# Phase A schedule rework: projection matmul and copy one slot earlier, variance-chain tail and logits scaling moved within the Vector stream

A Trainium2 kernel in raw Bass, reviewed for correctness before it was run.

## The reference

~~~python
import numpy as np
import jax
import jax.numpy as jnp
def _softmax(x, axis=-1):
    return jax.nn.softmax(x, axis=axis)
def _gelu(x):
    return jax.nn.gelu(x, approximate=True)
def _silu(x):
    return jax.nn.silu(x)
def _sigmoid(x):
    return jax.nn.sigmoid(x)
def _layernorm(x, axis=-1, eps=1e-05):
    m = jnp.mean(x, axis=axis, keepdims=True)
    v = jnp.var(x, axis=axis, keepdims=True)
    return (x - m) / jnp.sqrt(v + eps)
def _scatter_add(tgt, idx, src, axis=0):
    return tgt.at[idx].add(src)
def _segment_sum(src, seg, n):
    return jax.ops.segment_sum(src, seg, n)
kernel_name = 'mk_adj_ffn_d1_adj_r2_3ca6a2'
def setup_inputs(seed: int=0):
    np.random.seed(seed)
    _w = jnp.asarray
    def _rec_inputs():
        import jax
        import jax.numpy as jnp
        _gk = jax.random.key(seed)
        x = -0.0002928 + 1 * jax.random.normal(jax.random.fold_in(_gk, 1), (128, 128, 128), jnp.float32)
        _a = jax.random.bernoulli(jax.random.fold_in(_gk, 2), 0.125, (128, 128))
        adj = _a.astype(jnp.int32)
        return (x, adj)
    x, adj = _rec_inputs()
    def _L0_gnn_setup():
        import jax, jax.numpy as jnp
        import numpy as np
        LEAKY_ALPHA = 0.2
        key = jax.random.key(seed)
        k1, k2, k3, k4 = jax.random.split(key, 4)
        B, N, Fin, Fout = (8, 1024, 128, 128)
        h = jax.random.normal(k1, (B, N, Fin), dtype=jnp.float32)
        adj = jax.random.randint(k2, (N, N), 0, 2, dtype=jnp.int32)
        W = jax.random.normal(k3, (Fin, Fout), dtype=jnp.float32) * (1.414 * (6.0 / (Fin + Fout)) ** 0.5)
        a = jax.random.normal(k4, (2 * Fout, 1), dtype=jnp.float32) * (1.414 * (6.0 / (2 * Fout + 1)) ** 0.5)
        return {'h': h, 'adj': adj, 'W': W, 'a': a}
    _L0_gnn_all = _L0_gnn_setup()
    _L0_gnn_in = {k: v for k, v in _L0_gnn_all.items() if k in ('W', 'a')}
    del _L0_gnn_all
    def _L0_ffn_setup():
        import jax, jax.numpy as jnp
        import numpy as np
        TOP_K = 2
        LN_EPS = 1e-05
        key = jax.random.key(seed)
        ks = jax.random.split(key, 8)
        B, S, D, E, H = (16, 512, 128, 8, 512)
        x = jax.random.normal(ks[0], (B, S, D), dtype=jnp.float32)
        Wr = jax.random.normal(ks[1], (D, E), dtype=jnp.float32) * 0.1
        br = jnp.zeros((E,), dtype=jnp.float32)
        ln_g = jnp.ones((E, D), dtype=jnp.float32)
        ln_b = jnp.zeros((E, D), dtype=jnp.float32)
        W1 = jax.random.normal(ks[2], (E, D, H), dtype=jnp.float32) * (1.0 / np.sqrt(D))
        b1 = jnp.zeros((E, H), dtype=jnp.float32)
        W2 = jax.random.normal(ks[3], (E, H, D), dtype=jnp.float32) * (1.0 / np.sqrt(H))
        b2 = jnp.zeros((E, D), dtype=jnp.float32)
        return {'x': x, 'Wr': Wr, 'br': br, 'ln_g': ln_g, 'ln_b': ln_b, 'W1': W1, 'b1': b1, 'W2': W2, 'b2': b2}
    _L0_ffn_all = _L0_ffn_setup()
    _L0_ffn_in = {k: v for k, v in _L0_ffn_all.items() if k in ('Wr', 'br', 'ln_g', 'ln_b', 'W1', 'b1', 'W2', 'b2')}
    del _L0_ffn_all
    return {'x': x, 'adj': adj, 'L0_gnn_W': _L0_gnn_in['W'], 'L0_gnn_a': _L0_gnn_in['a'], 'L0_ffn_Wr': _L0_ffn_in['Wr'], 'L0_ffn_br': _L0_ffn_in['br'], 'L0_ffn_ln_g': _L0_ffn_in['ln_g'], 'L0_ffn_ln_b': _L0_ffn_in['ln_b'], 'L0_ffn_W1': _L0_ffn_in['W1'], 'L0_ffn_b1': _L0_ffn_in['b1'], 'L0_ffn_W2': _L0_ffn_in['W2'], 'L0_ffn_b2': _L0_ffn_in['b2']}
def reference(x, adj, L0_gnn_W, L0_gnn_a, L0_ffn_Wr, L0_ffn_br, L0_ffn_ln_g, L0_ffn_ln_b, L0_ffn_W1, L0_ffn_b1, L0_ffn_W2, L0_ffn_b2):
    import jax
    import jax.numpy as jnp
    def _L0_gnn_ref(h, adj, W, a):
        import jax, jax.numpy as jnp
        import numpy as np
        LEAKY_ALPHA = 0.2
        Fout = W.shape[1]
        Wh = jnp.einsum('bnf,fo->bno', h, W)
        a1 = a[:Fout, 0]
        a2 = a[Fout:, 0]
        s_i = Wh @ a1
        s_j = Wh @ a2
        e = jax.nn.leaky_relu(s_i[:, :, None] + s_j[:, None, :], negative_slope=LEAKY_ALPHA)
        N = Wh.shape[1]
        mask = (adj > 0) | jnp.eye(N, dtype=bool)
        e = jnp.where(mask[None, :, :], e, -jnp.inf)
        attention = jax.nn.softmax(e, axis=-1)
        attention = jnp.nan_to_num(attention, nan=0.0)
        h_prime = jnp.einsum('bij,bjo->bio', attention, Wh)
        return jax.nn.elu(h_prime)
    def _L0_ffn_ref(x, Wr, br, ln_g, ln_b, W1, b1, W2, b2):
        import jax, jax.numpy as jnp
        import numpy as np
        TOP_K = 2
        LN_EPS = 1e-05
        B, S, D = x.shape
        N = B * S
        xt = x.reshape(N, D)
        logits = xt @ Wr + br
        probs = jax.nn.softmax(logits, axis=-1)
        top_p, top_idx = jax.lax.top_k(probs, TOP_K)
        weights = top_p / top_p.sum(axis=-1, keepdims=True)
        mu = xt.mean(axis=-1, keepdims=True)
        var = ((xt - mu) ** 2).mean(axis=-1, keepdims=True)
        xn = (xt - mu) * jax.lax.rsqrt(var + LN_EPS)
        xe = xn[None, :, :] * ln_g[:, None, :] + ln_b[:, None, :]
        h = jax.nn.gelu(jnp.einsum('end,edh->enh', xe, W1) + b1[:, None, :], approximate=False)
        y = jnp.einsum('enh,ehd->end', h, W2) + b2[:, None, :]
        y_tok = jnp.transpose(y, (1, 0, 2))
        sel = jnp.take_along_axis(y_tok, top_idx[:, :, None], axis=1)
        out = (weights[:, :, None] * sel).sum(axis=1)
        return out.reshape(B, S, D)
    x = x + _L0_gnn_ref(_layernorm(x, axis=-1), adj, L0_gnn_W, L0_gnn_a)
    x = x + _L0_ffn_ref(_layernorm(x, axis=-1), L0_ffn_Wr, L0_ffn_br, L0_ffn_ln_g, L0_ffn_ln_b, L0_ffn_W1, L0_ffn_b1, L0_ffn_W2, L0_ffn_b2)
    return x
_drawn_inputs = setup_inputs
def setup_inputs(seed=0):
    import zlib
    import numpy as np
    out = dict(_drawn_inputs(seed))
    spreads = {'L0_ffn_br': (0.0, 0.1),
     'L0_ffn_ln_g': (1.0, 0.2),
     'L0_ffn_ln_b': (0.0, 0.286),
     'L0_ffn_b1': (0.0, 0.288),
     'L0_ffn_b2': (0.0, 0.1)}
    factors = {}
    for name, (base, spread) in spreads.items():
        noise = np.random.default_rng([zlib.crc32(name.encode()), seed]).standard_normal(out[name].shape)
        drawn = base * np.exp(spread * noise) if base else spread * noise
        out[name] = jnp.asarray(drawn.astype(out[name].dtype))
    for name, factor in factors.items():
        out[name] = (out[name] * factor).astype(out[name].dtype)
    return out
~~~

## The kernel before

This version passed the check below.

Parts that the change does not touch are left out, as marked.

~~~python
import concourse.bass as bass
from concourse import mybir
from contextlib import ExitStack
F32 = mybir.dt.float32
F16 = mybir.dt.float16
BF16 = mybir.dt.bfloat16
I32 = mybir.dt.int32
ALU = mybir.AluOpType
ACT = mybir.ActivationFunctionType
AXX = mybir.AxisListType.X
B, N, D = 128, 128, 128
E, H = 8, 512
HC = H // 128
GB = 4
NG = B // GB
CB = 8
BLK = 4 * GB
PAIRS = 2 * B * N
TP = 512
TC = TP // 128
NT = PAIRS // TP + E
RB, YB = 4, 2
CAP = B * N + TP
META = 4
ROW = D + META
EPS = 1e-5
ROUTE = 19
SLOPE = 0.2
GUESS = float(0x5f3759df)
NEG = -1e30
WS = 64.0
def program(nc, x, adj, W, a, Wr, br, ln_g, ln_b, W1, b1, W2, b2, out):
    ctx = ExitStack()
    with ctx:
        def sb(name, shape, dt=F32):
            return ctx.enter_context(nc.sbuf_tensor(name, shape, dt))
        def sem(name):
            return ctx.enter_context(nc.semaphore(name))
        rows_d = nc.dram_tensor("rows_d", [E * CAP + TP, ROW], I32).ap()
        y_d = nc.dram_tensor("y_d", [PAIRS, D], F32).ap()
        ps = ctx.enter_context(nc.psum_tensor("ps", [128, 8, 512], F32))
# ... lines 42 to 226 left out
        s_y_in = [sem(f"s_y_in{n}") for n in range(2)]
        def since(n, first):
            return not isinstance(n, int) or n >= first
        class Chain:
            def __init__(self, eng, sem, base, steps):
                self.eng, self.sem, self.base, self.steps, self.n = eng, sem, base, steps, 0
            def __call__(self, ins):
                self.step(ins)
                self.wait()
            def step(self, ins):
                self.n += 1
                ins.then_inc(self.sem, 1)
            def wait(self):
                self.eng.wait_ge(self.sem, self.base + self.n)
            def end(self):
                assert self.n == self.steps, self.n
        def group(g):
            return not isinstance(g, int) or 0 <= g < NG
        def of(g, b=None):
            return bass.ds(g * GB, GB) if b is None else bass.ds(g * GB + b, 1)
        def x1_of(g, b):
            return x1[:, of(g, b), :].rearrange("p a d -> p (a d)")
        LOOP_A = 8
        TURNS_A = (NG - 4 - LOOP_A) // 4
        def phase_a(eng, slot):
# ... lines 252 to 256 left out
            for s in range(LOOP_A + 4 * TURNS_A, NG + 5):
                slot(s, s % 4, (s - 5) // 4)
        def routes(s, k):
            return k == 1 and not (isinstance(s, int) and s < 5)
        FIRST_B = RB
        TURNS_B = (NT - FIRST_B - 2) // RB
# ... lines 263 to 290 left out
        def _(sp):
# ... lines 292 to 306 left out
            for n in range(2 * E):
                if n >= 1:
                    sp.wait_ge(s_w_staged, 16 * n)
                if n >= 2:
                    sp.wait_ge(s_w_lo, n - 1)
                if n >= 2 and n % 2 == 0:
                    sp.wait_ge(s_b1_mm, n // 2)
                if n % 2 == 0:
# ... lines 315 to 367 left out
        def _(pool):
# ... lines 369 to 383 left out
            def slot(s, k, j):
                g = s - 5
                if group(g):
                    pool.wait_ge(s_xn_lo, g + 1)
                    pool.wait_ge(s_rows, g + 1)
                    pool.nop(nofuse=True)
                    for n in range(2 * GB):
                        pool.indirect_dma_start(
                            rows_d[:, :], bass.IndirectOffsetOnAxis(ap=idx[:, (k + 3) % 4, n:n + 1], axis=0),
                            row_out[:, (k + 3) % 4, n % GB, :], None).then_inc(s_scat[(k + 3) % 4], 16)
            phase_a(pool, slot)
            def slot_b(s, k):
                if tile(s) and not (isinstance(s, int) and s < 0):
                    pool.wait_ge(s_yw, s + 1)
                    pool.nop(nofuse=True)
                    for c in range(TC):
                        pool.indirect_dma_start(
                            y_d[:, :],
                            bass.IndirectOffsetOnAxis(ap=y_idx[:, k, c:c + 1], axis=0),
                            yw[:, k % YB, c, :], None, bounds_check=PAIRS - 1,
                            oob_is_err=False).then_inc(s_y_out[k % YB], 16)
            phase_b(pool, slot_b)
        @block.scalar
        def _(act):
            def slot(s, k, j):
                if isinstance(s, int) and 0 <= s + 3 < E:
                    e = s + 3
                    act.wait_ge(s_cols, 2)
# ... lines 412 to 417 left out
                if group(g):
                    act.wait_ge(s_nmx, g + 1)
                    for b in range(GB):
                        last = act.activation(p[:, q, b, :], p[:, q, b, :], ACT.Exp, bias=nmx[:, q, b:b + 1],
                                              accum_out=sm[:, q, b:b + 1])
                    last.then_inc(s_p, 1)
                g, q = s, k % 2
                if group(g):
                    act.wait_ge(s_hp, g + 1)
                    act.activation(ex[:, q, :, :], hp[:, q, :, :], ACT.Exp).then_inc(s_ex, 1)
                g, q = s - 2, k % 2
                if group(g):
                    act.wait_ge(s_scales, g + 1)
                    if since(g, 2):
                        act.wait_ge(s_xT_ps, g - 1)
                        act.wait_ge(s_xn_lo, g - 1)
                    act.nop(nofuse=True)
                    for b in range(GB):
                        last = act.activation(xn[:, q, b, :], x1_of(g, b), ACT.Identity, bias=nbias2[:, q, b:b + 1],
                                              scale=rtot[:, q, b:b + 1])
                    last.then_inc(s_xn, 1)
                g, q = s + 2, k % 2
                if group(g):
                    act.wait_ge(s_wh_ps, g + 1)
                    if since(g, 2):
                        act.wait_ge(s_att_ps, g - 1)
                    act.copy(wh[:, q, :, :], ps_wh).then_inc(s_wh, 1)
                g, q = s + 2, k % 2
                if group(g):
                    act.wait_ge(s_s_ps, g + 1)
                    if since(g, 2):
                        act.wait_ge(s_leaky, g - 1)
                    act.activation(e_sc[:, q, :, :], ps_s, ACT.Relu, scale=SLOPE - 1.0).then_inc(s_relu, 1)
                g, q = s + 1, (k + 1) % 2
                if group(g):
                    act.wait_ge(s_pT_ps, g + 1)
                    if since(g, 2):
                        act.wait_ge(s_att_ps, g - 1)
                    act.copy(pT[:, q, :, :], ps_pT).then_inc(s_pT, 1)
                g, q = s - 2, k % 2
                if group(g):
                    act.wait_ge(s_xT_ps, g + 1)
                    if since(g, 2):
                        act.wait_ge(s_l_ps, g - 1)
                    act.copy(xnT[:, q, :, :], ps_xT).then_inc(s_xT, 1)
                g, q = s + 3, (k + 3) % 2
                if group(g):
                    act.wait_ge(s_nbias1, g + 1)
                    if since(g, 2):
                        act.wait_ge(s_hT_ps, g - 1)
                    act.nop(nofuse=True)
                    for b in range(GB):
                        last = act.activation(h[:, q, b, :], x1_of(g, b), ACT.Identity, bias=nbias1[:, q, b:b + 1],
                                              scale=rinv[:, q, b:b + 1])
                    last.then_inc(s_h, 1)
                if routes(s, k):
                    act.wait_ge(s_gap, j + 1)
                    act.activation(egap[:, :], gap[:, :], ACT.Exp).then_inc(s_egap, 1)
                g, q = s + 3, (k + 3) % 2
                if group(g):
                    act.wait_ge(s_hT_ps, g + 1)
                    if since(g, 2):
                        act.wait_ge(s_s_ps, g - 1)
                    act.copy(hT[:, q, :, :], ps_hT).then_inc(s_hT, 1)
            phase_a(act, slot)
            act.wait_ge(s_tab, 1)
            def slot_b(s, k):
                t, q = s + 2, k % 2
                if tile(t):
                    act.wait_ge(s_rT_ps, t + 1)
                    if since(t, 2):
                        act.wait_ge(s_up_ps, 2 * t - 2)
                    act.copy(rT[:, q, :], ps_rT(q)).then_inc(s_rT, 1)
                t, q = s + 1, (k + 1) % 2
                if tile(t):
                    e = act.value_load(tabs[0:1, bass.ds(t + NT, 1)], min_val=0, max_val=E - 1)
                    if since(t, 2):
                        act.wait_ge(s_hid_lo, 2 * t - 2)
                    for half in range(2):
                        act.wait_ge(s_up_ps, 2 * t + (half + 1))
                        act.nop(nofuse=True)
                        for c in range(half * HC // 2, (half + 1) * HC // 2):
                            last = act.activation(hid(q)[:, c, :], ps_up[:, c, :], ACT.Gelu,
# ... lines 501 to 503 left out
                if tile(t):
                    act.wait_ge(s_down_ps, t + 1)
                    act.wait_ge(s_sel, 3 * t + 3)
                    r = k % YB
                    if since(t, YB):
                        act.wait_ge(s_y_out[r], (t - r) * (16 * TC // YB))
                    for c in range(TC):
# ... lines 511 to 515 left out
        def _(dve):
            def spread(ap, shape, dim):
                return ap.unsqueeze(dim).to_broadcast(shape)
            dve.wait_ge(s_const, 16)
# ... lines 520 to 524 left out
            prep = Chain(dve, s_prep, 1, 4)
            prep(dve.tensor_scalar(mask_bias[:, :], adj_i[:, :], 0.0, None, ALU.is_gt))
            prep(dve.tensor_tensor(mask_bias[:, :], mask_bias[:, :], ident[:, :], ALU.max))
            prep(dve.tensor_scalar(mask_bias[:, :], mask_bias[:, :], 1.0, -NEG, ALU.subtract, ALU.mult))
            dve.tensor_copy(ident_b[:, :], ident[:, :])
            prep(dve.tensor_copy(mask_b[:, :], mask_bias[:, :]))
            prep.end()
            dve.memset(veps[:, :, :], 1.0).then_inc(s_veps_set, 1)
            dve.tensor_scalar(b2_h[:, :], b2_f[:, :], WS, None, ALU.mult).then_inc(s_b2_parts, 1)
            dve.wait_ge(s_b2_parts, 1)
            dve.scalar_tensor_tensor(b2_l[:, :], b2_f[:, :], WS, b2_h[:, :], ALU.mult, ALU.subtract).then_inc(s_b2_parts, 1)
            dve.wait_ge(s_cols_T, 1)
            dve.tensor_copy(cols[:, 0:50], ps[:, 0, 0:50]).then_inc(s_cols, 1)
            dve.wait_ge(s_cols, 1)
            dve.tensor_scalar(g_ws[:, :], cols[:, 32:40], WS, None, ALU.mult).then_inc(s_cols, 1)
            dve.wait_ge(s_wT_T, 1)
            dve.tensor_copy(w_gnnT[:, :], ps[:, 1, 0:128]).then_inc(s_wT, 1)
# ... lines 542 to 547 left out
            def stats(g, q, st, s_stats):
                dve.nop(nofuse=True)
                for b in range(GB):
                    last = dve.bn_stats(st[:, q, b, :], x1_of(g, b))
                last.then_inc(s_stats, 1)
            def mean_variance(g, q, st, mv, s_stats, s_aggr):
                dve.wait_ge(s_stats, g + 1)
                dve.nop(nofuse=True)
                for b in range(GB):
                    last = dve.bn_aggr(mv[:, q, b, :], st[:, q, b, :])
                last.then_inc(s_aggr, 1)
            ALLE = [128, BLK, E]
            def picks(j, c):
                dve.wait_ge(s_l, j * 4 + 4)
                c(dve.tensor_tensor(lg[:, :, :], lg[:, :, :], spread(br_rep[:, :], ALLE, 1), ALU.add))
                for src, top, oh, n in ((lg, top1, oh1, 0), (lg2, top2, oh2, 1)):
                    c(dve.tensor_reduce(top[:, :], src[:, :, :], AXX, ALU.max))
                    c(dve.tensor_tensor(eq[:, :, :], src[:, :, :], spread(top[:, :], ALLE, 2), ALU.is_equal))
                    c(dve.tensor_tensor(eq[:, :, :], eq[:, :, :], spread(rev[:, :], ALLE, 1), ALU.mult))
                    c(dve.tensor_reduce(pick[:, n, :], eq[:, :, :], AXX, ALU.max))
                    c(dve.tensor_tensor(oh[:, :, :], spread(pick[:, n, :], ALLE, 2), spread(rev[:, :], ALLE, 1),
                                        ALU.is_equal))
                    if n == 0:
                        c(dve.scalar_tensor_tensor(lg2[:, :, :], oh1[:, :, :], -3e38, lg[:, :, :], ALU.mult, ALU.add))
                        dve.tensor_copy(seen_b[:, :], seen[:, :]).then_inc(s_seen, 1)
                dve.tensor_tensor(both[:, :, :], oh1[:, :, :], oh2[:, :, :], ALU.add).then_inc(s_both, 1)
                dve.tensor_tensor(gap[:, :], top2[:, :], top1[:, :], ALU.subtract).then_inc(s_gap, 1)
            def places(j, c, k, ids_of):
                dve.wait_ge(s_both, j + 1)
                c(dve.tensor_reduce(blk_sum[:, :], both[:, :, :].rearrange("p b e -> p e b"), AXX, ALU.add))
                dve.tensor_tensor(seen[:, :], seen[:, :], blk_sum[:, :], ALU.add)
                dve.wait_ge(s_egap, j + 1)
                c(dve.tensor_scalar(den[:, :], egap[:, :], 1.0, None, ALU.add))
                c(dve.reciprocal(den[:, :], den[:, :]))
                c(dve.tensor_scalar(den[:, :], den[:, :], 1.0 / WS, None, ALU.mult))
                c(dve.tensor_tensor(meta[:, :, 3], den[:, :], egap[:, :], ALU.mult))
                dve.tensor_tensor(meta[:, :, 2], den[:, :], meta[:, :, 3], ALU.subtract)
                dve.tensor_copy(meta[:, :, 1], pick[:, 0, :])
                dve.tensor_copy(meta[:, :, 0], ids[:, ids_of])
                dve.wait_ge(s_rank_ps, j + 1)
                c(dve.tensor_tensor(rk[:, :, :], ps_r, spread(ecap[:, :], ALLE, 1), ALU.add))
                dve.tensor_tensor(eq[:, :, :], rk[:, :, :], oh1[:, :, :], ALU.mult)
                c(dve.tensor_tensor(lg2[:, :, :], rk[:, :, :], oh2[:, :, :], ALU.mult))
                dve.tensor_reduce(pos[:, 0, :], eq[:, :, :], AXX, ALU.add)
                dve.tensor_reduce(pos[:, 1, :], lg2[:, :, :], AXX, ALU.add).then_inc(s_pos, 1)
            def rows(k):
                dve.tensor_copy(row_out[:, k, :, D:ROW].bitcast(F32), meta[:, k * GB:(k + 1) * GB, :])
                dve.tensor_copy(idx[:, k, :].rearrange("p (n b) -> p n b", n=2),
                                pos[:, :, k * GB:(k + 1) * GB]).then_inc(s_rows, 1)
            def slot(s, k, j):
                if isinstance(s, int) and 0 <= s + 3 < E:
                    e = s + 3
                    v = slice(e * H, (e + 1) * H)
                    dve.wait_ge(s_w_hi, 2 * e + 1)
                    dve.scalar_tensor_tensor(w1l[:, v], w_stage[:, 0, :], g_ws[:, e:e + 1], w1h[:, v],
                                             ALU.mult, ALU.subtract).then_inc(s_w_lo, 1)
                    dve.wait_ge(s_w_hi, 2 * e + 2)
                    dve.scalar_tensor_tensor(w2l[:, v], w_stage[:, 1, :], WS, w2h[:, v],
                                             ALU.mult, ALU.subtract).then_inc(s_w_lo, 1)
                    if e == E - 1:
                        dve.wait_ge(s_b1_mm, E)
                        dve.tensor_tensor(b1c[:, :], ps[:, 7, 0:E * HC], cols[:, 0:E * HC], ALU.add).then_inc(s_b1c, 1)
                q, q1 = k % 2, (k + 1) % 2
                if group(s - 5) and k != 1:
                    rows((k + 3) % 4)
                roots = group(s + 3) or group(s - 1)
                v = veps[:, q1, :]
                if roots:
                    r = Chain(dve, s_root, (s + 3) * 9, 9)
                if group(s):
                    dve.wait_ge(s_p, s + 1)
                    dve.reciprocal(rsm[:, q, :], sm[:, q, :]).then_inc(s_rsm, 1)
                if roots:
                    if group(s + 3):
                        dve.wait_ge(s_veps1, s + 4)
                    if group(s - 1):
                        dve.wait_ge(s_vqe, s)
                    r.step(dve.tensor_scalar(half_bits[:, :], v.bitcast(I32), 1, None, ALU.logical_shift_right))
                if group(s + 1):
                    dve.wait_ge(s_relu, s + 2)
                    if since(s, 1):
                        dve.wait_ge(s_pT_ps, s)
                    dve.tensor_tensor(p[:, q1, :, :], ps_s, e_sc[:, q1, :, :], ALU.add).then_inc(s_leaky, 1)
                if roots:
                    r.wait()
                    r.step(dve.tensor_scalar(guess[:, :].bitcast(I32), half_bits[:, :], -1.0, GUESS, ALU.mult, ALU.add))
                if group(s + 1):
                    dve.wait_ge(s_leaky, s + 2)
                    dve.tensor_reduce(nmx[:, q1, :], p[:, q1, :, :], AXX, ALU.max, negate=True).then_inc(s_nmx, 1)
                if roots:
                    r.wait()
                    r.step(dve.tensor_tensor(root[:, :], guess[:, :], guess[:, :], ALU.mult))
                if group(s):
                    dve.wait_ge(s_rsm, s + 1)
                    dve.wait_ge(s_att_ps, s + 1)
                    dve.tensor_tensor(hp[:, q, :, :], ps_att, spread(rsm[:, q, :], [128, GB, D], 2),
                                      ALU.mult).then_inc(s_hp, 1)
                if roots:
                    r.wait()
                    r.step(dve.scalar_tensor_tensor(root[:, :], root[:, :], -0.1875, v, ALU.mult, ALU.mult))
                if group(s + 4):
                    dve.wait_ge(s_x_in, (s + 4 - q) * 8 + 16)
                    stats(s + 4, q, st1, s_stats1)
                if roots:
                    r.wait()
                    r.step(dve.scalar_tensor_tensor(root[:, :], root[:, :], 0.5625, guess[:, :], ALU.add, ALU.mult))
                g, kg = s - 3, (k + 1) % 4
                if group(g):
                    dve.wait_ge(s_xn, g + 1)
                    if since(g, 4):
                        dve.wait_ge(s_scat[kg], (g - kg) * 32)
                    hi, lo = (row_out[:, kg, :, n * D // 2:(n + 1) * D // 2].bitcast(F16) for n in range(2))
                    dve.tensor_copy(hi, xn[:, q1, :, :]).then_inc(s_xn_hi, 1)
                if roots:
                    r.wait()
                    r.step(dve.tensor_tensor(guess[:, :], root[:, :], root[:, :], ALU.mult))
                if group(s):
                    dve.wait_ge(s_ex, s + 1)
                    dve.scalar_tensor_tensor(x1[:, of(s), :], ex[:, q, :, :], 1.0, x1[:, of(s), :],
                                             ALU.min, ALU.add).then_inc(s_elu, 1)
                if group(g):
                    dve.wait_ge(s_xn_hi, g + 1)
                    dve.tensor_tensor(lo, xn[:, q1, :, :], hi, ALU.subtract).then_inc(s_xn_lo, 1)
                if roots:
                    r.wait()
                    r.step(dve.scalar_tensor_tensor(ratio[:, :], guess[:, :], 64 / 9, v, ALU.mult, ALU.mult))
                if group(s + 4):
                    mean_variance(s + 4, q, st1, mv1, s_stats1, s_aggr1)
                if roots:
                    r.wait()
                    r.step(dve.scalar_tensor_tensor(guess[:, :], ratio[:, :], -10 / 3, ratio[:, :], ALU.add, ALU.mult))
                if group(s):
                    dve.wait_ge(s_elu, s + 1)
                    dve.scalar_tensor_tensor(x1[:, of(s), :], hp[:, q, :, :], 0.0, x1[:, of(s), :],
                                             ALU.max, ALU.add).then_inc(s_x1, 1)
                if roots:
                    r.wait()
                    r.step(dve.scalar_tensor_tensor(rinv[:, q1, :], guess[:, :], 5.0, root[:, :], ALU.add, ALU.mult))
                if group(s + 4):
                    dve.wait_ge(s_aggr1, s + 5)
                    dve.tensor_scalar(veps[:, q, 0:GB], mv1[:, q, :, 1], EPS, None, ALU.add).then_inc(s_veps1, 1)
                if roots:
                    r.wait()
                    r.end()
                if group(s + 3):
                    dve.scalar_tensor_tensor(nbias1[:, q1, :], mv1[:, q1, :, 0], -1.0, rinv[:, q1, 0:GB],
                                             ALU.mult, ALU.mult).then_inc(s_nbias1, 1)
                if group(s - 1):
                    dve.tensor_tensor(rtot[:, q1, :], rinv[:, q1, GB:2 * GB], rinv[:, q1, 2 * GB:], ALU.mult).then_inc(s_rtot, 1)
                    dve.tensor_tensor(unsc[:, q1, :], veps[:, q1, 2 * GB:], rinv[:, q1, 2 * GB:], ALU.mult)
                if group(s):
                    dve.wait_ge(s_x1, s + 1)
                    stats(s, q, st2, s_stats2)
                if group(s - 1):
                    dve.wait_ge(s_rtot, s)
                    dve.scalar_tensor_tensor(nbias2[:, q1, :], mv2[:, q1, :, 0], -1.0, rtot[:, q1, :],
                                             ALU.mult, ALU.mult).then_inc(s_scales, 1)
                if group(s):
                    mean_variance(s, q, st2, mv2, s_stats2, s_aggr2)
                if group(s - 2):
                    dve.wait_ge(s_l_ps, s - 1)
                    dve.tensor_tensor(lg[:, (k + 2) % 4 * GB:((k + 2) % 4 + 1) * GB, :], ps_l,
                                      spread(unsc[:, q, :], [128, GB, E], 2), ALU.mult).then_inc(s_l, 1)
                if routes(s, k):
                    c = Chain(dve, s_route, j * ROUTE, ROUTE)
                    picks(j, c)
                if group(s):
                    dve.wait_ge(s_aggr2, s + 1)
                    dve.tensor_scalar(veps[:, q, GB:2 * GB], mv2[:, q, :, 1], EPS, None, ALU.add).then_inc(s_veps2, 1)
                if group(s):
                    dve.wait_ge(s_veps2, s + 1)
                    dve.reciprocal(rec2[:, q, :], veps[:, q, GB:2 * GB]).then_inc(s_rec2, 1)
                if routes(s, k):
                    places(j, c, k, bass.ds(j * BLK, BLK))
                    c.end()
                if group(s):
                    dve.wait_ge(s_rec2, s + 1)
                    dve.tensor_tensor(veps[:, q, 2 * GB:], rec2[:, q, :], mv2[:, q, :, 1], ALU.mult).then_inc(s_vq, 1)
                if group(s - 5) and k == 1:
                    dve.wait_ge(s_pos, j + 1)
                    rows((k + 3) % 4)
                if group(s):
                    dve.wait_ge(s_vq, s + 1)
                    dve.tensor_scalar(veps[:, q, 2 * GB:], veps[:, q, 2 * GB:], EPS, None, ALU.add).then_inc(s_vqe, 1)
            phase_a(dve, slot)
            c = Chain(dve, s_tab_chain, 0, 33)
            c(dve.tensor_copy(seen_b[:, :], seen[:, :]))
            dve.wait_ge(s_cnt_ps, 1)
            dve.memset(t0[:, 0:1], 0.0)
            dve.tensor_copy(tabs[:, 2 * NT:], ps[0:1, 7, 0:E])
            c(dve.tensor_scalar(til_i[:, :], ps[:, 7, 0:E], TP - 1.0, None, ALU.add))
            c(dve.tensor_scalar(til_i[:, :], til_i[:, :], TP.bit_length() - 1, None, ALU.logical_shift_right))
            c(dve.tensor_copy(til[:, :], til_i[:, :]))
            c(dve.tensor_tensor_scan(t0[:, 1:], til[:, :], zero8[:, :], 0.0, ALU.add, ALU.add))
            c(dve.tensor_scalar(jump[:, :], til[:, :], -float(TP), float(CAP), ALU.mult, ALU.add))
            c(dve.memset(ef[:, :], 0.0))
            c(dve.tensor_scalar(rf[:, :], tile_no[:, :], float(TP), None, ALU.mult))
            for e in range(1, E):
                c(dve.tensor_scalar(past[:, :], tile_no[:, :], t0[:, e:e + 1], None, ALU.is_ge))
                c(dve.tensor_tensor(ef[:, :], ef[:, :], past[:, :], ALU.add))
                c(dve.scalar_tensor_tensor(rf[:, :], past[:, :], jump[:, e - 1:e], rf[:, :], ALU.mult, ALU.add))
            c(dve.tensor_scalar(past[:, :], tile_no[:, :], t0[:, E:E + 1], None, ALU.is_lt))
            c(dve.scalar_tensor_tensor(rf[:, :], rf[:, :], -float(E * CAP), past[:, :], ALU.add, ALU.mult))
            c(dve.tensor_scalar(tabs[:, 0:NT], rf[0:1, :], float(E * CAP), None, ALU.add))
            c(dve.tensor_scalar(code[:, :], ef[:, :], -1.0, float(E), ALU.mult, ALU.add))
            c.end()
            dve.tensor_copy(tabs[:, NT:2 * NT], ef[0:1, :]).then_inc(s_tab, 1)
            def slot_b(s, k):
                t, q, kr = s + 1, (k + 1) % 2, (k + 1) % RB
                if tile(t):
                    meta_in = row_in[:, kr, :, D:ROW].bitcast(F32)
                    dve.wait_ge(s_rT_ps, t + 1)
                    if since(t, RB):
                        dve.wait_ge(s_y_out[kr % YB], (t - kr) * (16 * TC // YB) + (kr // YB + 1 - RB // YB) * 16 * TC)
                    dve.nop(nofuse=True)
                    dve.tensor_scalar(is_first[:, :], meta_in[:, :, 1], code[:, bass.ds(t, 1)], None,
                                      ALU.is_equal).then_inc(s_sel, 1)
                    dve.wait_ge(s_sel, 3 * t + 1)
# ... lines 766 to 769 left out
                if tile(t):
                    if since(t, 2):
                        dve.wait_ge(s_down_ps, t - 1)
                    for half in range(2):
# ... lines 774 to 789 left out
        def _(pe):
            pe.wait_ge(s_const, 16)
            pe.wait_ge(s_w_rows, 16 * 9)
            pe.transpose(ps[:, 0, 0:50], small_rows[0:50, :], ident[0:50, 0:50]).then_inc(s_cols_T, 1)
            pe.transpose(ps[:, 1, 0:128], w_gnn[:, :], ident[:, :]).then_inc(s_wT_T, 1)
            pe.wait_ge(s_cols, 1)
            pe.wait_ge(s_wT, 1)
            pe.matmul(ps[:, 2, 0:2], w_gnnT[:, :], cols[:, 48:50], start=True, stop=True)
            pe.matmul(ps[:, 2, 2:2 + E], ones_row[:, :], br_row[:, :], start=True, stop=True).then_inc(s_wa_mm, 1)
            pe.wait_ge(s_reps, 1)
            def transposes(dst, src, q):
                for b in range(GB):
                    last = pe.transpose(dst[:, b, :], src[:, q, b, :], ident[:, :])
                return last
            def slot(s, k, j):
                if isinstance(s, int) and 0 <= s + 3 < E:
                    e = s + 3
                    pe.wait_ge(s_w_staged, 16 * (2 * e + 1))
                    for c in range(HC):
                        last = pe.matmul(ps[:, 7, e * HC + c:e * HC + c + 1], w_stage[:, 0, c * 128:(c + 1) * 128],
                                         cols[:, 40 + e:41 + e], start=True, stop=True)
                    last.then_inc(s_b1_mm, 1)
                g, q = s + 2, k % 2
                if group(g):
                    pe.wait_ge(s_hT, g + 1)
                    if since(g, 1):
                        pe.wait_ge(s_wh, g)
                    for b in range(GB):
                        last = pe.matmul(ps_wh[:, b, :], hT[:, q, b, :], w_gnn[:, :], start=True, stop=True)
                    last.then_inc(s_wh_ps, 1)
                    if since(g, 1):
                        pe.wait_ge(s_leaky, g)
                    pe.matmul(ps_s, ident_b[:, :], mask_b[:, :].unsqueeze(1).to_broadcast([128, GB, 128]),
                              start=True, stop=False)
                    pe.matmul(ps_s, wa2_rep[:, :], hT[:, q, :, :], start=False, stop=False)
                    for b in range(GB):
                        last = pe.matmul(ps_s[:, b, :], hT[:, q, b, :], wa1_rep[:, :], start=False, stop=b == GB - 1)
                    last.then_inc(s_s_ps, 1)
                g, q = s + 1, (k + 1) % 2
                if group(g):
                    pe.wait_ge(s_p, g + 1)
                    if since(g, 1):
                        pe.wait_ge(s_pT, g)
                    transposes(ps_pT, p, q).then_inc(s_pT_ps, 1)
                g, q = s - 2, k % 2
                if group(g):
                    pe.wait_ge(s_xn, g + 1)
                    if since(g, 1):
                        pe.wait_ge(s_xT, g)
                    transposes(ps_xT, xn, q).then_inc(s_xT_ps, 1)
                g, q = s + 1, (k + 1) % 2
                if group(g):
                    pe.wait_ge(s_pT, g + 1)
                    pe.wait_ge(s_wh, g + 1)
                    if since(g, 1):
                        pe.wait_ge(s_hp, g)
                    for b in range(GB):
                        last = pe.matmul(ps_att[:, b, :], pT[:, q, b, :], wh[:, q, b, :], start=True, stop=True)
                    last.then_inc(s_att_ps, 1)
                g, q = s - 2, k % 2
                if group(g):
                    pe.wait_ge(s_xT, g + 1)
                    if since(g, 1):
                        pe.wait_ge(s_l, g)
                    for b in range(GB):
                        last = pe.matmul(ps_l[:, b, :], xnT[:, q, b, :], wr[:, :], start=True, stop=True)
                    last.then_inc(s_l_ps, 1)
                g, q = s + 3, (k + 3) % 2
                if group(g):
                    pe.wait_ge(s_h, g + 1)
                    if since(g, 1):
                        pe.wait_ge(s_hT, g)
                    transposes(ps_hT, h, q).then_inc(s_hT_ps, 1)
                if routes(s, k):
                    pe.wait_ge(s_seen, j + 1)
                    pe.wait_ge(s_both, j + 1)
                    pe.wait_ge(s_b1c, 1)
                    if not (isinstance(j, int) and j == 0):
                        if since(j, 1):
                            pe.wait_ge(s_route, j * ROUTE)
                    pe.matmul(ps_r, ones_b[:, :], seen_b[:, :].unsqueeze(1).to_broadcast([128, BLK, E]),
                              start=True, stop=False)
                    for b in range(BLK - 1):
                        pe.matmul(ps_r[:, b + 1:BLK, :], ones_b[:, :],
                                  both[:, b:b + 1, :].to_broadcast([128, BLK - 1 - b, E]),
                                  start=False, stop=False)
                    last = pe.matmul(ps_r, tri_b[:, :], both[:, :, :], start=False, stop=True)
                    last.then_inc(s_rank_ps, 1)
            phase_a(pe, slot)
            pe.wait_ge(s_tab_chain, 1)
            pe.matmul(ps[:, 7, 0:E], ones_b[:, :], seen_b[:, :], start=True, stop=True).then_inc(s_cnt_ps, 1)
            pe.wait_ge(s_b2_moved, 32)
            pe.wait_ge(s_tab, 1)
            expert_of = {}
            def expert(t, k):
                e = expert_of.get(k)
                if e is None:
                    e = pe.value_load(tabs[0:1, bass.ds(t + NT, 1)], min_val=0, max_val=E - 1)
                expert_of.clear()
                expert_of[k] = e
                return e
            def slot_b(s, k):
                t, q, kr = s + 2, k % 2, (k + 2) % RB
                if tile(t):
                    pe.wait_ge(s_rows_in[kr], (t - kr) * (16 // RB) + 16)
                    if since(t, 2):
                        pe.wait_ge(s_rT, t - 1)
                    for part in range(2):
# ... lines 898 to 903 left out
                if tile(t):
                    e = expert(t, (k + 1) % RB)
                    pe.wait_ge(s_rT, t + 1)
                    if since(t, 1):
                        pe.wait_ge(s_gelu, 2 * t)
                    for c in range(HC):
                        v = bass.ds(e * H + c * 128, 128)
                        pe.matmul(ps_up[:, c, :], w1h[:, v], rT[:, q, 0:TP], start=True, stop=False)
                        pe.matmul(ps_up[:, c, :], w1h[:, v], rT[:, q, TP:], start=False, stop=False)
                        last = pe.matmul(ps_up[:, c, :], w1l[:, v], rT[:, q, 0:TP], start=False, stop=True)
                        if c % (HC // 2) == HC // 2 - 1:
                            last.then_inc(s_up_ps, 1)
                t, q = s, k % 2
                if tile(t):
                    e = expert(t, k)
                    pe.wait_ge(s_hid_lo, 2 * t + 2)
                    if since(t, 2):
                        pe.wait_ge(s_yw, t - 1)
                    pe.matmul(ps_y(q), ones2[:, :], b2_hl[:, bass.ds(e * D, D)].unsqueeze(1).to_broadcast([2, TC, D]),
                              start=True, stop=False)
                    for c in range(HC):
                        v = bass.ds(e * H + c * D, D)
                        for part, w in ((hid_h, w2h), (hid_l, w2h), (hid_h, w2l)):
                            for n in range(TC):
                                last = pe.matmul(ps_y(q)[:, n, :], part(q)[:, c, n * 128:(n + 1) * 128], w[:, v],
                                                 start=False, stop=c == HC - 1 and w is w2l and n == TC - 1)
                    last.then_inc(s_down_ps, 1)
            phase_b(pe, slot_b)
_INS = ['x', 'adj', 'L0_gnn_W', 'L0_gnn_a', 'L0_ffn_Wr', 'L0_ffn_br', 'L0_ffn_ln_g', 'L0_ffn_ln_b', 'L0_ffn_W1',
        'L0_ffn_b1', 'L0_ffn_W2', 'L0_ffn_b2']
_OUTS = [((B, N, D), 'float32')]
def kernel(**inputs):
# ... lines 936 to 941 left out
    for name in _INS:
        v = _np.ascontiguousarray(inputs[name])
        arrays[f"in_{name}_dram"] = v
        args.append(nc.dram_tensor(f"in_{name}_dram", v.shape, _mybir.dt.from_np(v.dtype), kind="ExternalInput").ap())
    for i, (shape, dtype) in enumerate(_OUTS):
        dt = _mybir.dt.from_np(_np.dtype(dtype))
        args.append(nc.dram_tensor(f"out_{i}_dram", shape, dt, kind="ExternalOutput").ap())
# ... lines 949 to 953 left out
~~~

## The change

The change shortens the per-slot critical path of the software-pipelined attention phase. The projection `Wh` of group s+3 is computed and copied out at the end of the slot that builds `hT`, so the next slot opens directly with the score matmuls. On the Vector engine the last two steps of the second layer-norm's variance move from the end of slot s to the start of slot s+1. The logits scaling and the routing `Exp` move to places where their inputs should already be ready.

~~~diff
--- before.py
+++ after.py
@@ -437,14 +437,8 @@
                                               scale=rtot[:, q, b:b + 1])
                     last.then_inc(s_xn, 1)
                 g, q = s + 2, k % 2
                 if group(g):
-                    act.wait_ge(s_wh_ps, g + 1)
-                    if since(g, 2):
-                        act.wait_ge(s_att_ps, g - 1)
-                    act.copy(wh[:, q, :, :], ps_wh).then_inc(s_wh, 1)
-                g, q = s + 2, k % 2
-                if group(g):
                     act.wait_ge(s_s_ps, g + 1)
                     if since(g, 2):
                         act.wait_ge(s_leaky, g - 1)
                     act.activation(e_sc[:, q, :, :], ps_s, ACT.Relu, scale=SLOPE - 1.0).then_inc(s_relu, 1)
@@ -469,17 +463,23 @@
                     for b in range(GB):
                         last = act.activation(h[:, q, b, :], x1_of(g, b), ACT.Identity, bias=nbias1[:, q, b:b + 1],
                                               scale=rinv[:, q, b:b + 1])
                     last.then_inc(s_h, 1)
-                if routes(s, k):
-                    act.wait_ge(s_gap, j + 1)
-                    act.activation(egap[:, :], gap[:, :], ACT.Exp).then_inc(s_egap, 1)
                 g, q = s + 3, (k + 3) % 2
                 if group(g):
                     act.wait_ge(s_hT_ps, g + 1)
                     if since(g, 2):
                         act.wait_ge(s_s_ps, g - 1)
                     act.copy(hT[:, q, :, :], ps_hT).then_inc(s_hT, 1)
+                g, q = s + 3, (k + 3) % 2
+                if group(g):
+                    act.wait_ge(s_wh_ps, g + 1)
+                    if since(g, 2):
+                        act.wait_ge(s_att_ps, g - 1)
+                    act.copy(wh[:, q, :, :], ps_wh).then_inc(s_wh, 1)
+                if routes(s, k):
+                    act.wait_ge(s_gap, j + 1)
+                    act.activation(egap[:, :], gap[:, :], ACT.Exp).then_inc(s_egap, 1)
             phase_a(act, slot)
             act.wait_ge(s_tab, 1)
             def slot_b(s, k):
                 t, q = s + 2, k % 2
@@ -593,8 +593,12 @@
             def rows(k):
                 dve.tensor_copy(row_out[:, k, :, D:ROW].bitcast(F32), meta[:, k * GB:(k + 1) * GB, :])
                 dve.tensor_copy(idx[:, k, :].rearrange("p (n b) -> p n b", n=2),
                                 pos[:, :, k * GB:(k + 1) * GB]).then_inc(s_rows, 1)
+            def logits(s, k, q):
+                dve.wait_ge(s_l_ps, s - 1)
+                dve.tensor_tensor(lg[:, (k + 2) % 4 * GB:((k + 2) % 4 + 1) * GB, :], ps_l,
+                                  spread(unsc[:, q, :], [128, GB, E], 2), ALU.mult).then_inc(s_l, 1)
             def slot(s, k, j):
                 if isinstance(s, int) and 0 <= s + 3 < E:
                     e = s + 3
                     v = slice(e * H, (e + 1) * H)
@@ -607,30 +611,34 @@
                     if e == E - 1:
                         dve.wait_ge(s_b1_mm, E)
                         dve.tensor_tensor(b1c[:, :], ps[:, 7, 0:E * HC], cols[:, 0:E * HC], ALU.add).then_inc(s_b1c, 1)
                 q, q1 = k % 2, (k + 1) % 2
-                if group(s - 5) and k != 1:
-                    rows((k + 3) % 4)
                 roots = group(s + 3) or group(s - 1)
                 v = veps[:, q1, :]
                 if roots:
                     r = Chain(dve, s_root, (s + 3) * 9, 9)
+                if group(s - 1):
+                    dve.wait_ge(s_rec2, s)
+                    dve.tensor_tensor(v[:, 2 * GB:], rec2[:, q1, :], mv2[:, q1, :, 1], ALU.mult).then_inc(s_vq, 1)
                 if group(s):
                     dve.wait_ge(s_p, s + 1)
                     dve.reciprocal(rsm[:, q, :], sm[:, q, :]).then_inc(s_rsm, 1)
-                if roots:
-                    if group(s + 3):
-                        dve.wait_ge(s_veps1, s + 4)
-                    if group(s - 1):
-                        dve.wait_ge(s_vqe, s)
-                    r.step(dve.tensor_scalar(half_bits[:, :], v.bitcast(I32), 1, None, ALU.logical_shift_right))
+                if group(s - 5) and k != 1:
+                    rows((k + 3) % 4)
+                if group(s - 1):
+                    dve.wait_ge(s_vq, s)
+                    dve.tensor_scalar(v[:, 2 * GB:], v[:, 2 * GB:], EPS, None, ALU.add).then_inc(s_vqe, 1)
                 if group(s + 1):
                     dve.wait_ge(s_relu, s + 2)
                     if since(s, 1):
                         dve.wait_ge(s_pT_ps, s)
                     dve.tensor_tensor(p[:, q1, :, :], ps_s, e_sc[:, q1, :, :], ALU.add).then_inc(s_leaky, 1)
                 if roots:
-                    r.wait()
+                    if group(s + 3):
+                        dve.wait_ge(s_veps1, s + 4)
+                    if group(s - 1):
+                        dve.wait_ge(s_vqe, s)
+                    r(dve.tensor_scalar(half_bits[:, :], v.bitcast(I32), 1, None, ALU.logical_shift_right))
                     r.step(dve.tensor_scalar(guess[:, :].bitcast(I32), half_bits[:, :], -1.0, GUESS, ALU.mult, ALU.add))
                 if group(s + 1):
                     dve.wait_ge(s_leaky, s + 2)
                     dve.tensor_reduce(nmx[:, q1, :], p[:, q1, :, :], AXX, ALU.max, negate=True).then_inc(s_nmx, 1)
@@ -703,33 +711,26 @@
                     dve.scalar_tensor_tensor(nbias2[:, q1, :], mv2[:, q1, :, 0], -1.0, rtot[:, q1, :],
                                              ALU.mult, ALU.mult).then_inc(s_scales, 1)
                 if group(s):
                     mean_variance(s, q, st2, mv2, s_stats2, s_aggr2)
-                if group(s - 2):
-                    dve.wait_ge(s_l_ps, s - 1)
-                    dve.tensor_tensor(lg[:, (k + 2) % 4 * GB:((k + 2) % 4 + 1) * GB, :], ps_l,
-                                      spread(unsc[:, q, :], [128, GB, E], 2), ALU.mult).then_inc(s_l, 1)
                 if routes(s, k):
                     c = Chain(dve, s_route, j * ROUTE, ROUTE)
+                    logits(s, k, q)
                     picks(j, c)
                 if group(s):
                     dve.wait_ge(s_aggr2, s + 1)
                     dve.tensor_scalar(veps[:, q, GB:2 * GB], mv2[:, q, :, 1], EPS, None, ALU.add).then_inc(s_veps2, 1)
+                if group(s - 2) and not routes(s, k):
+                    logits(s, k, q)
                 if group(s):
                     dve.wait_ge(s_veps2, s + 1)
                     dve.reciprocal(rec2[:, q, :], veps[:, q, GB:2 * GB]).then_inc(s_rec2, 1)
                 if routes(s, k):
                     places(j, c, k, bass.ds(j * BLK, BLK))
                     c.end()
-                if group(s):
-                    dve.wait_ge(s_rec2, s + 1)
-                    dve.tensor_tensor(veps[:, q, 2 * GB:], rec2[:, q, :], mv2[:, q, :, 1], ALU.mult).then_inc(s_vq, 1)
                 if group(s - 5) and k == 1:
                     dve.wait_ge(s_pos, j + 1)
                     rows((k + 3) % 4)
-                if group(s):
-                    dve.wait_ge(s_vq, s + 1)
-                    dve.tensor_scalar(veps[:, q, 2 * GB:], veps[:, q, 2 * GB:], EPS, None, ALU.add).then_inc(s_vqe, 1)
             phase_a(dve, slot)
             c = Chain(dve, s_tab_chain, 0, 33)
             c(dve.tensor_copy(seen_b[:, :], seen[:, :]))
             dve.wait_ge(s_cnt_ps, 1)
@@ -812,13 +813,8 @@
                 g, q = s + 2, k % 2
                 if group(g):
                     pe.wait_ge(s_hT, g + 1)
                     if since(g, 1):
-                        pe.wait_ge(s_wh, g)
-                    for b in range(GB):
-                        last = pe.matmul(ps_wh[:, b, :], hT[:, q, b, :], w_gnn[:, :], start=True, stop=True)
-                    last.then_inc(s_wh_ps, 1)
-                    if since(g, 1):
                         pe.wait_ge(s_leaky, g)
                     pe.matmul(ps_s, ident_b[:, :], mask_b[:, :].unsqueeze(1).to_broadcast([128, GB, 128]),
                               start=True, stop=False)
                     pe.matmul(ps_s, wa2_rep[:, :], hT[:, q, :, :], start=False, stop=False)
@@ -859,8 +855,16 @@
                     pe.wait_ge(s_h, g + 1)
                     if since(g, 1):
                         pe.wait_ge(s_hT, g)
                     transposes(ps_hT, h, q).then_inc(s_hT_ps, 1)
+                g, q = s + 3, (k + 3) % 2
+                if group(g):
+                    pe.wait_ge(s_hT, g + 1)
+                    if since(g, 1):
+                        pe.wait_ge(s_wh, g)
+                    for b in range(GB):
+                        last = pe.matmul(ps_wh[:, b, :], hT[:, q, b, :], w_gnn[:, :], start=True, stop=True)
+                    last.then_inc(s_wh_ps, 1)
                 if routes(s, k):
                     pe.wait_ge(s_seen, j + 1)
                     pe.wait_ge(s_both, j + 1)
                     pe.wait_ge(s_b1c, 1)
~~~

## The check

The check is the build for the chip, then a run in the instruction-level simulator with its race detector on. The run must end, and the outputs must be finite and agree with the reference within bounds. The ways it can end:

A. it passes
B. a data race: two accesses to the same memory (SBUF, PSUM or DRAM) that nothing orders, a PSUM bank conflict among them
C. a semaphore race: a wait that different increments can meet, or an increment or clear that is not ordered with a wait and can change what the wait sees
D. deadlock or hang: instructions wait on each other for ever, whether the build finds the cycle, the simulator stops, or the run times out
E. NaN or inf turns up in an output or on the way
F. wrong values: finite, but they differ from the reference by more than the check allows
G. a read of memory that was never written or still holds another tile's data, or an access out of bounds
H. the build refuses the kernel: no space, an operand or instruction that the hardware rules do not allow, or a check of the builder such as low-precision accumulation
I. the chip stops the program with an error

## The review, before the run

The riskiest part is the one-slot shift of `wh`, since two engines and two double buffers meet there.

**`ps_wh`.** PE writes group g=s+3 after `pe.wait_ge(s_wh, g)`, so groups 0..g-1 have been copied out. ACT reads it after `act.wait_ge(s_wh_ps, g + 1)`. Each semaphore has one writer and gains one count per group. The first group runs at s=-3 and the last at s=28, slots that already ran `hT` for s+3. The hidden PSUM layout gives eight names for eight banks. Bank sharing would matter because, as the Trainium skill's PSUM page says, collisions go by bank and quadrant. Nothing in the diff suggests sharing.

**`wh[:, q]`.** The index `(k + 3) % 2` equals g%2. The earlier reader is attention for g-2, and `act.wait_ge(s_att_ps, g - 1)` covers it. That attention is PE's s+1 work in the same slot, ahead of the new matmul. The consumer still waits `s_wh >= s+2` in slot s, which ACT now meets in slot s-2.

**`hT[:, q]`.** ACT overwrites group g-2 after `s_s_ps >= g-1`. Both PE readers of g-2 come first: `wh` in slot g-5 and the scores in slot g-4. ACT has also waited on `s_wh_ps` for that group. The scores keep their `s_hT >= g+1` wait, and the moved matmul has its own.

**Deadlock, slot s.**
- PE order is scores(s+2), pT, xT, att, l, hT(s+3), wh(s+3), rank.
- ACT order is p, ex, xn, relu, pT, xnT, h, hT, wh, egap.
- PE's `wh` needs ACT's `hT`, which needs PE's `hT`, then ACT's `h`, then DVE's `nbias1`. DVE issues `nbias1` before `picks`.
- `egap` waits for `s_gap` from `picks`; `picks` needs PE's `l`, which precedes `hT`.
- `places` waits for `s_egap` and `s_rank_ps`. Neither producer waits on `places` of the same slot. No cycle.
- The expert-staging handshake gains only edges to earlier slots.

**Variance tail.** Slot s now handles group s-1 with q1. `rec2[:, q1]`, `mv2[:, q1]` and `veps[:, q1, GB:]` all belong to s-1, while later writes for group s use q. The waits `s_rec2 >= s`, `s_vq >= s` and `s_vqe >= s` equal the counts after groups 0..s-1. Same-engine read-after-write needs these waits (Trainium skill, VectorE page), and all three are present. The previous users of `veps[q1, 2*GB:]` are the slot s-2 root chain and `unsc`, both earlier on DVE, and later waited DVE instructions lie between. The last group runs at s=32, where `group(31)` holds. At s<=0 the third block is still the memset 1.0, as before. `v[:, 2 * GB:]` is [128,4], matching `rec2`, and `v` has been rebound from the weight slice before use.

**Root chain.** `r(...)` steps and waits once, then `r.step(guess)` makes n=2; the remaining seven steps bring n to 9. `r.end()` holds. The bases `(s + 3) * 9` run contiguously from s=-3 to 32.

**Logits.** Routing slots are s=5,9,...,33, so s-2 is 3..31 and always a valid group. The helper is called exactly once per group, in one branch or the other. In routing slots it precedes `picks`, so `s_l` reaches j*4+4 before that wait. `unsc[:, q]` was written in slot s-1, and later waited DVE instructions lie between. PE's next `l` still waits on `s_l`.

**`rows`.** It moved a few instructions later in the same slot. `pos` was already waited on in the k==1 slot. The scatter reuse wait for that `row_out` index was made in slot s-2. Slot 36 still emits group 31.

**`egap`.** ACT rewrites it only after `s_gap >= j+1`, which follows the previous `places` on DVE.

**Numerics.** Operands and formulas are identical. No new dtype, shape or uninitialised read appears.

The place that deserves least trust is the `wh`/`hT` shift, because the PSUM layout and buffer declarations are not shown. Its waits close with the numbers above.

Chances: A 93%, B 2%, C 1%, D 2%, E 0.5%, F 0.5%, G 0.5%, H 0.4%, I 0.1%.

Forecast: A.

## The result

The version passed the check.

## Which parts matter

Each of these was run through the same check:

- the change without its part at lines 611 to 625 (from `if group(s - 5) and k != 1:`) of the kernel before: was refused by the build ("AssertionError: 10 /   line 733, in _: phase_a(dve, slot) /   line 253, in phase_a: slot(s, s % 4, (s - 5) // 4)")
- the change without its part at lines 729 to 863 (from `if group(s):`) of the kernel before: deadlocked ("DeadlockException: Deadlock detected! / simulate(): machine quiescent with 42 timeline(s) still parked — deadlock: /   core 0 I-101: parked on SemWait { wait: SyncWait { sync_type: semaphore, id: 112, ant_name: Some("s_w_lo"), wait_mode: sem_ge_imm, wait_value: Some(9), wait_reg: None }, receive_overhead_ns: 0 }")

## Why

The version passed, so the build, the ordering checks and the values all held. The two runs with a part left out show two places where the halves of a move must travel together.

**Variance tail on the Vector stream.** In slot s the code handles group s-1. It waits `dve.wait_ge(s_rec2, s)`, writes `v[:, 2 * GB:]` with an `s_vq` increment, waits `dve.wait_ge(s_vq, s)`, adds `EPS`, and the root chain then waits `s_vqe >= s`. Each count is what groups 0 to s-1 give. The parity is consistent: `rec2[:, q1]`, `mv2[:, q1]` and `veps[:, q1, GB:]` all belong to s-1, while group s writes with `q`; the first block `veps[:, q1, 0:GB]` belongs to group s+3.

**The slip with the old ending kept.** The run without lines 729 to 863 keeps the last step of the old tail, the wait on `s_vq` and the `EPS` add at the end of the slot, and deadlocks; the `s_vq` step before it has moved.
- At s=0, the first slot where `group(s)` holds, the Vector engine ends the slot on `dve.wait_ge(s_vq, s + 1)`, which asks for 1.
- The only increment for group 0 now stands under `if group(s - 1)` in slot 1, later in the same stream. The engine waits on its own later instruction.
- The printed parked wait agrees. `s_w_lo` gains two per expert and e = s+3, so slot 0 leaves it at 8. The ninth increment stands at the head of slot 1, after the stuck wait.
- The value 9 fits `sp.wait_ge(s_w_lo, n - 1)` at n=10. That wait is a victim of the stuck Vector stream.

The same left-out part also restores the old place of the `wh` matmul on the Tensor engine. The Vector self-wait is enough to stop the run. Whether the Tensor half alone would stop it is not run.

**Root chain count.** The printed chain has `r(half_bits)`, `r.step(guess)` and seven more steps, which is nine. Without lines 611 to 625 the old `half_bits` step stays beside the new one, so the count is ten. `assert self.n == self.steps, self.n` then refused the build with 10. That assertion came first. The same variant has no `s_vq` or `s_vqe` increment left, but the run says nothing about that.

**The `wh` shift.** The `wh` matmul and the `wh` copy moved one slot earlier together; the `hT` work stayed in its slot.
- The Tensor engine writes `ps_wh` after `pe.wait_ge(s_wh, g)`, and the Scalar engine copies it after `act.wait_ge(s_wh_ps, g + 1)`.
- The copy into `wh[:, q]` waits `s_att_ps >= g - 1`, so the attention of group g-2 has finished reading. That attention stands earlier in the same Tensor slot.
- `hT[:, q]` is overwritten after `s_s_ps >= g - 1`. The scores of g-2 come after its `wh` matmul in Tensor order, so both readers are covered.
- Moving only one of the two streams is not run as a separate case.

**Logits.** Routing slots are s = 5, 9, …, 33, where s-2 lies in 3 to 31. One branch calls `logits` in a routing slot and the other uses `not routes(s, k)`, so each group is scaled once. In routing slots it stands before `picks`, whose `dve.wait_ge(s_l, j * 4 + 4)` needs that increment. Placing it after `picks` would make the engine wait on itself; that is not run.

**`egap` last on the Scalar stream.** `picks` gives `s_gap`, and `places` waits for `s_egap`. Neither the `hT` nor the `wh` copy depends on `places` of the same slot, so there is no cycle.

The evidence does not settle which individual moved waits are needed, nor whether the rework is faster. The PSUM layout and the head of `phase_a` are not printed.

## On a chip

The pass leaves open how the streams fall in time on a chip; the Trainium skill's "PSUM — Partial Sum Buffer" page says that two engines on one bank and quadrant at once raise an error there, and the bank layout of this kernel is not printed. `unsc` is written without an increment of its own and read one slot later; the skill's "VectorE: DVE Perf Modes" page measured stale same-engine reads only between consecutive instructions, and the code has many in between. Nothing shown measures speed.

## The review in hindsight

The review was right. The step that decided it was treating each moved piece as a pair of wait and increment and counting both in the new slot. It found that "The waits `s_rec2 >= s`, `s_vq >= s` and `s_vqe >= s` equal the counts after groups 0..s-1", and that the root chain "makes n=2; the remaining seven steps bring n to 9". Those are the two places where the runs with a part left out fail, one by a wait on a later instruction of the same engine and one by a count of ten.

Its order lists for the Tensor and Scalar slots also closed the waits of the `wh` shift from printed lines.

One claim was weaker than it sounded. "The hidden PSUM layout gives eight names for eight banks" is a count of names, and bank 7 is also addressed directly in `ps[:, 7, ...]`, so names do not map one to one onto banks by that count alone. The review did mark this as the place of least trust, and the run with the race detector raised nothing there.

## What to carry to other kernels

When work in a software-pipelined loop moves to another slot, move the wait and the increment together and recount each wait threshold against the increments that can come before it; on the same engine those are the ones earlier in program order. A wait left behind ahead of the only increment that can meet it, on the same engine, stops that engine for good, and the wait reported may belong to another engine further down the line. When a step moves within a counted chain, check that the old copy is gone; here an assertion on the step count caught it at build time.
